# A change to a kernel

A Trainium2 kernel in raw Bass. Each change is traced through the code before it is run; then its result is given, and at the end why.

## The inputs

From the reference program:

~~~python
kernel_name = 'mk_adj_ffn_d1_adj_r2_2ec9cd'
~~~

The reference program's inputs, by name, type and shape:

~~~text
x: float32 [4096, 128]
adj: int32 [4096, 4096]
L0_gnn_inlayer2: float32 [4096, 128]
L0_gnn_W: float32 [128, 128]
L0_gnn_b: float32 [128]
L0_gnn_w1: float32 [128]
L0_gnn_b1: float32 [1]
L0_gnn_w2: float32 [128]
L0_gnn_b2: float32 [1]
L0_ffn_gate_w: float32 [128, 8]
L0_ffn_gate_b: float32 [8]
L0_ffn_W1: float32 [8, 128, 256]
L0_ffn_b1: float32 [8, 256]
L0_ffn_W2: float32 [8, 256, 128]
L0_ffn_b2: float32 [8, 128]
~~~

## The kernel

This version passes the check below. Parts that the changes do not touch are left out, as marked.

~~~python
from contextlib import ExitStack
import concourse.bass as bass
from concourse import mybir
P = 128
ALU = mybir.AluOpType
ACT = mybir.ActivationFunctionType
F32 = mybir.dt.float32
F16 = mybir.dt.float16
U8 = mybir.dt.uint8
U32 = mybir.dt.uint32
I32 = mybir.dt.int32
AX_X = mybir.AxisListType.X
# ... lines 13 to 16 left out
X_SCALE = 1024.0
W_SCALE = 256.0
C_SCALE = 64.0
ROUND = 2.0 ** 23
def gnn_moe_kernel(nc, x, adj, in2, gnn_w, gnn_b, gnn_w1, gnn_b1, gnn_w2, gnn_b2,
                   gate_w, gate_b, W1, b1, W2, b2, sorted_x, choice_y, out):
    N, D = x.shape
    E, _, H = W1.shape
    NK = N // P
    ST = 512
    NS = N // ST
    TS = ST // P
# ... lines 29 to 37 left out
    FC = H // P
    LAG = 2
    RW = D + 4
    TW = 256
    TP = TW // P
    XR = 12
# ... lines 44 to 54 stand in the diff
        def sb(name, shape, dt=F32):
            return ctx.enter_context(nc.sbuf_tensor(name, shape, dt))
        def sem(name):
            return ctx.enter_context(nc.semaphore(name))
        bank = ctx.enter_context(nc.psum_tensor("bank", [P, 8, 512], F32))
        maskT = sb("maskT", [P, 2, ST // 32, NB, 32, 4], U8)
        mask = sb("mask", [P, SLOTS, PS_, QJ], U8)
        g_row = sb("g_row", [P, N])
        Y = sb("Y", [P, NK, D])
        x2 = sb("x2", [P, NK, D])
        share1 = sb("share1", [P, N])
        rows = sb("rows", [P, NK, RW])
        share3 = sb("share3", [P, N])
# ... lines 68 to 73 left out
        row_id = rows[:, :, D].bitcast(I32)
# ... lines 75 to 128 left out
        b1T = sb("b1T", [P, E * FC])
        b2hl = sb("b2hl", [2, E * D], F16)
        upper = sb("upper", [2, 1])
        lower = sb("lower", [2, 1])
        ones16 = sb("ones16", [P, P], F16)
        scale16 = sb("scale16", [2, P], F16)
# ... lines 135 to 139 left out
        expert = sb("expert", [1, NT], I32)
# ... lines 141 to 145 left out
        xt = carve(XR * TP * RW).rearrange("p (r s w) -> p r s w", r=XR, s=TP)
        xt16 = xt.bitcast(F16)
        xt_id = xt.bitcast(I32)
        xtT = carve(2 * TW).bitcast(F16).rearrange("p (r v t) -> p r v t", r=2, v=2)
        h = carve(2 * FC * TW).rearrange("p (r f t) -> p r f t", r=2, f=FC)
        hh = carve(HR * FC * TW // 2).bitcast(F16).rearrange("p (r f t) -> p r f t", r=HR, f=FC)
        hl = carve(HR * FC * TW // 2).bitcast(F16).rearrange("p (r f t) -> p r f t", r=HR, f=FC)
# ... lines 153 to 159 stand in the diff
        lg = gr[:, 0:256].rearrange("p (n e) -> p n e", e=E)
        pr = gr[:, 256:512].rearrange("p (n e) -> p n e", e=E)
        code = gr[:, 512:768].rearrange("p (n e) -> p n e", e=E)
        sel1 = gr[:, 768:1024].rearrange("p (n e) -> p n e", e=E)
        sel2 = gr[:, 1024:1280].rearrange("p (n e) -> p n e", e=E)
        sels = gr[:, 768:1280].rearrange("p (v n e) -> p v n e", v=2, e=E)
        rowv = gr[:, 1280:1280 + 6 * NK].rearrange("p (v n) -> p v n", v=6)
        sel16 = gr[:, 1472:1600].bitcast(F16).rearrange("p (n e) -> p n e", e=E)
        place = gr[:, 1600:1856].rearrange("p (n e) -> p n e", e=E)
# ... lines 169 to 175 stand in the diff
        tend = gr[:, 2640:2648]
        cw = gr[:, 2960:2960 + (NK - HEAD * TS) * E].rearrange("p (n e) -> p n e", e=E)
        tile_e = gr[0:1, 2900:2900 + NT]
        past = gr[0:1, 2648:2648 + NT * E].rearrange("p (t e) -> p t e", e=E)
# ... lines 180 to 186 stand in the diff
        small_in = sem("small_in")
        late_in = sem("late_in")
# ... lines 189 to 196 left out
        dve_const = sem("dve_const")
        brep_done = sem("brep_done")
# ... lines 199 to 204 stand in the diff
        filled = sem("filled")
        g_copied = sem("g_copied")
# ... lines 207 to 224 left out
        wsplit = sem("wsplit")
        gate_split = sem("gate_split")
        whi_made = sem("whi_made")
# ... lines 228 to 233 left out
        oT_copied = sem("oT_copied")
        n_ready = sem("n_ready")
        post_step = sem("post_step")
# ... lines 237 to 244 left out
        x2_kept = sem("x2_kept")
# ... lines 246 to 251 left out
        xtc_ready = sem("xtc_ready")
# ... lines 253 to 257 left out
        cw_ready = sem("cw_ready")
        expert_ready = sem("expert_ready")
        ids_moved = sem("ids_moved")
        sorted_in = [sem(f"sorted_in{v}") for v in range(2)]
        xt_in = [sem(f"xt_in{i}") for i in range(XR)]
# ... lines 263 to 265 left out
        gelu_done = sem("gelu_done")
# ... lines 267 to 269 left out
        y_done = sem("y_done")
        y_out = [sem(f"y_out{i}") for i in range(YR)]
        dh_ready = sem("dh_ready")
        dgelu_done = sem("dgelu_done")
        dhigh_done = sem("dhigh_done")
        dlow_done = sem("dlow_done")
# ... lines 276 to 282 stand in the diff
        def need(eng, s, v):
            if not (isinstance(v, int) and v <= 0):
                eng.wait_ge(s, v)
# ... lines 286 to 289 left out
        adj_v = adj.rearrange("(t s i) (q j) -> t q i s j", s=ST // 32, i=32, q=Q)
        out_v = out.rearrange("(n t p) d -> n p t d", t=TS, p=P)
        sums = bank[:, 5:8:2, :].rearrange("p b (t c) -> p b t c", c=256)
        ROWS = (1, 2, 5, 6, 7, 4)
# ... lines 294 to 302 stand in the diff
            half = NK // 2
            sp.dma_start(W_sb[:], gnn_w).then_inc(small_in, 16)
            for v, src in enumerate((gnn_w1, gnn_w2)):
                sp.dma_start(w_col[:, v:v + 1], src.rearrange("(p a) -> p a", a=1)).then_inc(small_in, 16)
            for n in range(2):
                part = slice(n * half, (n + 1) * half)
                sp.dma_start(in2_j[:, part], by_k(in2)[:, part]).then_inc(in2_in[n], 16)
            sp.wait_ge(f1row_ready, NB)
            sp.dma_start(x2[:], x.rearrange("(n p) d -> p n d", p=P)).then_inc(xn_in, 16)
            sp.wait_ge(c_used, NK)
            sp.wait_ge(y_rows, NK + 1)
            sp.wait_ge(S_ready, 1)
# ... lines 315 to 327 stand in the diff
                        sp.wait_ge(s_in, 16 * HEAD * TS)
                    sp.wait_ge(turned, NS * NP)
                if t >= XR:
# ... lines 331 to 346 stand in the diff
            for s in range(HEAD + 1, NS):
                store_dense(s)
            sp.wait_ge(out_done, 16 * NS)
        @block.gpsimd
        def _(pool):
            pool.memset(lower[:], 1.0).then_inc(pool_step, 1)
# ... lines 353 to 370 left out
            pool.tensor_scalar(upper[:], lower[:], -1.0, 1.0, ALU.mult, ALU.add).then_inc(pool_step, 1)
# ... lines 372 to 389 left out
            def split(raw, hi, lo, done):
                n, splits[0] = splits[0], splits[0] + 1
                pool.tensor_scalar(raw, raw, W_SCALE, None, ALU.mult).then_inc(w_step, 1)
# ... lines 393 to 395 left out
                pool.tensor_tensor(lo, raw, hi, ALU.subtract).then_inc(done, 1)
# ... lines 397 to 409 left out
            pool.iota(row_id, [[P, NK]], base=0, channel_multiplier=1)
            pool.iota(tile_i[:], [[1, NT]], base=0, channel_multiplier=0).then_inc(pool_step, 1)
            pool.wait_ge(pool_step, 10)
# ... lines 413 to 430 stand in the diff
                                   ALU.subtract).then_inc(xlp_ready, 1)
            def place_row(v, n):
                pool.indirect_dma_start(out=sorted_x, out_offset=bass.IndirectOffsetOnAxis(ap=slot_i[:, v, n:n + 1].bitcast(U32), axis=0),
                                        in_=rows[:, n], in_offset=None).then_inc(sorted_in[v], 16)
# ... lines 435 to 441 stand in the diff
                for i in range(TP):
                    pool.indirect_dma_start(out=choice_y, out_offset=bass.IndirectOffsetOnAxis(ap=xt_id[:, t % XR, i, D:D + 1].bitcast(U32), axis=0),
                                            in_=y_sb[:, t % YR, i], in_offset=None).then_inc(y_out[t % YR], 16)
            for s in range(4, NS):
# ... lines 446 to 452 stand in the diff
                    pool.iota(fill[:, :, D].bitcast(I32), [[P, YR * TP]], base=2 * N, channel_multiplier=1).then_inc(fill_made, 1)
            low_rows(4)
# ... lines 455 to 462 left out
            pool.wait_ge(xs_ready, NS)
            pool.tensor_copy(x2[:, (NS - 1) * TS:NS * TS, :], xs[:]).then_inc(x2_kept, 1)
            for t in range(NT):
                place_choice(t)
# ... lines 467 to 478 stand in the diff
        @block.scalar
        def _(act):
# ... lines 481 to 486 left out
            for n, (dst, src) in enumerate(small):
                if len(src.shape) == 3:
                    src = src.rearrange("p a e -> p (a e)")
                act.dma_start(dst, src).then_inc(small_in if n < 1 else late_in, 16)
            act.wait_ge(dve_const, 1)
            in2T_t = in2T.rearrange("d (b e q a1 a0) -> d a0 e q b a1", a0=8, e=4, q=Q, b=NB)
            for b in range(NB):
                act.wait_ge(in2t_ready, b + 1)
                act.activation(in2T_t[:, b], bank[:, TURN[b % 4], :].rearrange("p (e q b a) -> p e q b a", e=4, q=Q, b=NB),
                               ACT.Copy).then_inc(in2t_act, 1)
            act.wait_ge(b1_ready, 1)
            act.activation(b1T[:], bank[:, 3, 0:E * FC], ACT.Copy).then_inc(b1_copied, 1)
            act.wait_ge(mv1_ready, 1)
            act.activation(sd1[:], mv1[:, :, 1], ACT.Sqrt, bias=eps[:]).then_inc(sd1_ready, 1)
            def normed(k0, k1):
                for k in range(k0, k1):
                    act.activation(xin[:, k], x_j[:, k], ACT.Identity, bias=nmrs[:, k:k + 1],
                                   scale=rs1[:, k:k + 1]).then_inc(xin_made, 1)
# ... lines 505 to 509 left out
            def g_part(b):
                act.wait_ge(f1row_ready, b + 1)
                act.activation(g_row[:, ST * b:ST * b + ST], bank[:, ROWS[b % len(ROWS)], :],
                               ACT.Exp, bias=bias_g[:], scale=STEEP).then_inc(grow_ready, 1)
            g_part(0)
            normed(NK // 2, NK)
            def post_a(s, par):
                act.wait_ge(c_used, s * NK + NK)
                act.activation(oT[:], bank[:, par, :], ACT.Copy).then_inc(oT_copied, 1)
            def post_b(s):
                act.wait_ge(xs_ready, s + 1)
                act.activation(x2[:, bass.ds(s * TS, TS), :], xs[:], ACT.Copy).then_inc(x2_kept, 1)
            def post_std(s):
                act.wait_ge(mv2_ready, s + 1)
                act.activation(sd2[:], mv2[:, :, 1], ACT.Sqrt, bias=eps2[:], scale=X_SCALE ** -2).then_inc(sd2_ready, 1)
            def post_c(s):
                if s < NS - 1:
                    act.wait_ge(x2_kept, s + 1)
# ... lines 528 to 530 left out
                for t in range(TS):
                    ins = act.activation(xn2[:, t], xs[:, t], ACT.Identity, bias=nmr[:, t:t + 1], scale=rs2[:, t:t + 1])
                ins.then_inc(xn2_ready, 1)
                act.wait_ge(xn2_ready, s + 1)
# ... lines 535 to 540 stand in the diff
            def route_exp(r):
                n0, n1 = GROUP[r]
                act.wait_ge(lgd_ready, r + 1)
                act.activation(pr[:, n0:n1], lg[:, n0:n1], ACT.Exp).then_inc(pr_ready, 1)
            def supertile(s, first=False, last=False):
                par = s % 2
                for p in range(STEPS):
                    if first:
                        for k in range(AHEAD + 4 * p, min(AHEAD + 4 * p + 4, NK)):
                            act.activation(Y[:, k, 0:D - 1], x_j[:, k, 0:D - 1], ACT.Identity, bias=nmru[:, k:k + 1],
# ... lines 551 to 558 stand in the diff
                        post_std(s - 1)
                    if p == 4 and not first:
                        post_c(s - 1)
                    if p == 5 and not first:
                        post_d(s - 1)
                    if p == 1 and s == 2:
# ... lines 565 to 570 stand in the diff
                g_part(b)
# ... lines 572 to 621 stand in the diff
            steps = [0, 0]
            def link(ins):
# ... lines 624 to 632 left out
            dve.tensor_scalar(b_rep, ones[:], b_col[:], None, ALU.mult).then_inc(brep_done, 1)
            dve.wait_ge(gc_done, 1)
            dve.tensor_copy(G12[:], bank[:, 4, 0:4]).then_inc(g_copied, 1)
# ... lines 636 to 652 left out
            for n in range(2):
                dve.wait_ge(xj_in[n], 64)
                last = stats(n * B1, (n + 1) * B1)
# ... lines 656 to 696 left out
            POST = 3
            def post_0(s):
                dve.wait_ge(oT_copied, s + 1)
                dve.tensor_scalar(empty[:], oT[:], 0.0, None, ALU.is_equal).then_inc(empty_ready, 1)
            def post_a(s):
                dve.wait_ge(n_ready, s + 1)
                dve.reciprocal(rinv[:].rearrange("p (b t) -> p b t", b=2), sums[:, :, :, D]).then_inc(rinv_ready, 1)
            def post_sum(s):
                dve.wait_ge(rinv_ready, s + 1)
                for t in range(TS):
                    own = x2[:, s * TS + t] if isinstance(s, int) else x2[:, bass.ds(s * TS + t, 1), :].squeeze(1)
                    ins = dve.scalar_tensor_tensor(xs[:, t], sums[:, t // 2, t % 2, 0:D], rinv[:, t:t + 1],
                                                   own, ALU.mult, ALU.add)
                ins.then_inc(xs_ready, 1)
            def post_b(s, n):
                if n == 0:
                    dve.wait_ge(xs_ready, s + 1)
                    for t in range(TS):
                        ins = dve.bn_stats(st2[:, t], xs[:, t])
                    ins.then_inc(post_step, 1)
                if n == 1:
                    for t in range(TS):
                        ins = dve.bn_aggr(mv2[:, t], st2[:, t])
                    ins.then_inc(mv2_ready, 1)
                if n == 2:
                    dve.wait_ge(sd2_ready, s + 1)
                    dve.reciprocal(rs2[:], sd2[:]).then_inc(post_step, 1)
                if n == 3:
                    dve.scalar_tensor_tensor(nmr[:], mv2[:, :, 0], -1.0, rs2[:], ALU.mult, ALU.mult).then_inc(nmr_ready, 1)
# ... lines 726 to 738 left out
            def route_a(r):
                n0, n1 = GROUP[r]
                dve.wait_ge(lg_kept, n1 // TS)
                L = lg[:, n0:n1, :]
                link(dve.tensor_reduce(rowv[:, 0, n0:n1], L, AX_X, ALU.max))
                tt(L, L, rowv[:, 0, n0:n1].unsqueeze(2).to_broadcast([P, n1 - n0, E]), ALU.subtract).then_inc(lgd_ready, 1)
            def route_b(r):
                n0, n1 = GROUP[r]
                g = n1 - n0
                L, Pr, code_, s1, s2 = (t[:, n0:n1, :] for t in (lg, pr, code, sel1, sel2))
                row = lambda v: rowv[:, v, n0:n1]
                tok = lambda v: row(v).unsqueeze(2).to_broadcast([P, g, E])
# ... lines 751 to 757 left out
                for chosen, t, top in ((s1, Pr, 4), (s2, L, 5)):
# ... lines 759 to 770 left out
                    if chosen is s1:
                        yield
                        dve.wait_ge(dve_step, done)
                        done = mark(dve.scalar_tensor_tensor(L, s1, -2.0, Pr, ALU.mult, ALU.add))
                        yield
                        dve.wait_ge(dve_step, done)
# ... lines 777 to 783 stand in the diff
                    dve.wait_ge(dve_step, done)
# ... lines 785 to 797 stand in the diff
                done = mark(dve.tensor_scalar(tcount, bank[:, 4, ST - E:ST], 1.0 / TW, 0.5 - 0.5 / TW, ALU.mult, ALU.add))
                yield
                dve.wait_ge(dve_step, done)
                done = mark(dve.tensor_scalar(tcount, tcount, ROUND, -ROUND, ALU.add, ALU.add))
# ... lines 802 to 821 left out
                dve.tensor_scalar(slot_i[:, :, n0:n1], slot[:, :, n0:n1], 0.0, None,
                                  ALU.add).then_inc(slot_ready, 1)
# ... lines 824 to 828 left out
                done = mark(dve.tensor_reduce(tile_e, past, AX_X, ALU.add))
                yield
                dve.wait_ge(dve_step, done)
                dve.tensor_scalar(expert[:], tile_e, float(E - 1), None,
# ... lines 833 to 839 stand in the diff
                    if k == 0:
                        dve.wait_ge(turned, (s + 1) * NP)
                    if k == 0:
                        dve.wait_ge(grow_ready, 1 if first else NB)
# ... lines 844 to 849 stand in the diff
                        at[:, par, :, k // 4, k % 4, :], ALU.max, ALU.min).then_inc(c_ready, 1)
                    if s == 1 and k == 2:
# ... lines 852 to 868 left out
                    if s == 2 and 16 <= k < 24:
# ... lines 870 to 874 left out
                        dve.wait_ge(whi_made, v + 1)
# ... lines 876 to 885 stand in the diff
                link(dve.tensor_reduce(all_rows[:], bank[:, 3, :].rearrange("p (e d) -> p d e", d=D), AX_X, ALU.add))
                link(dve.tensor_scalar(all_rows[:], all_rows[:], ident[:, D - 1:D], None, ALU.mult))
                link(dve.tensor_copy(all_h[:, 0:D], all_rows[:]))
# ... lines 889 to 900 stand in the diff
                dve.tensor_scalar(hh[:, t % HR], h[:, t % 2], C_SCALE, None, ALU.mult).then_inc(hh_done, 1)
            def low(t):
                dve.wait_ge(hh_done, t + 1)
# ... lines 904 to 955 stand in the diff
            pe.wait_ge(brep_done, 1)
            mm(bank[:, 4, 0:2], W_sb[:], w_col[:], start=True, stop=True)
            mm(bank[:, 4, 2:4], b_rep, w_col[:], start=True, stop=True).then_inc(gc_done, 1)
# ... lines 959 to 977 left out
            pe.transpose(bank[:, 3, 0:E * FC], b1_sb[:], ident[0:E * FC, 0:E * FC]).then_inc(b1_ready, 1)
# ... lines 979 to 990 left out
            def post_a(s):
                pe.wait_ge(all_ready, 1)
                pe.wait_ge(oT_copied, s + 1)
                for t in range(TS):
                    mm(sums[:, t // 2, t % 2, 0:D + 1], oT[:, P * t:P * t + P], back[:, 0:D + 1], start=True, stop=False)
                    if t == 0:
                        pe.wait_ge(empty_ready, s + 1)
                    mm(sums[:, t // 2, t % 2, 0:D + 1], empty[:, P * t:P * t + P], all_h[:], start=False, stop=False)
                    ins = mm(sums[:, t // 2, t % 2, 0:D + 1], empty[:, P * t:P * t + P], all_l[:], start=False, stop=True)
                ins.then_inc(n_ready, 1)
            def post_b(s):
                if s < HEAD + 1:
                    pe.wait_ge(xlp_ready, s + 1)
                else:
                    pe.wait_ge(xld_ready, s - HEAD)
                dst = bank[:, 5, :].bitcast(F16)
                for v in range(2):
                    for t in range(TS):
                        col = v * ST + P * t
                        ins = pe.transpose(dst[:, col:col + P], rows16[:, s * TS + t, v * D:v * D + D], ident16[:])
                ins.then_inc(xt_ready, 1)
            def post_c(s):
                pe.wait_ge(gate_split, 1)
                pe.wait_ge(xtc_ready, s + 1)
                for t in range(TS):
                    dst = bank[:, 7, 2 * E * t:2 * E * t + 2 * E]
# ... lines 1017 to 1019 left out
            def rank():
                n0, g = 0, HEAD * TS
# ... lines 1022 to 1031 left out
            def supertile(s, first=False, last=False):
                par = s % 2
                for k in range(NK):
                    if first:
                        pe.wait_ge(y_rows, k + 2)
                    pe.wait_ge(c_ready, s * NK + k + 1)
                    mm(bank[:, par, :], Y[:, k], c[:, k % CR], start=(k == 0), stop=(k == NK - 1)).then_inc(c_used, 1)
# ... lines 1039 to 1044 left out
                    if not first and k == 4:
                        post_a(s - 1)
                    if not first and k == 24:
# ... lines 1048 to 1054 stand in the diff
                row_sum(n)
# ... lines 1056 to 1068 stand in the diff
                        ins = pe.transpose(dst[:, col:col + P], xt16[:, t % XR, i, v * D:v * D + D], ident16[:])
# ... lines 1070 to 1119 stand in the diff
                for t in range(TS):
                    for f in range(FC):
                        y, wh, wl = dst[:, D * t:D * t + D], w2hl[:, FC * e + f, 0], w2hl[:, FC * e + f, 1]
                        hh_, hl_ = (w[:, r, f, P * t:P * t + P] for w in (hdh, hdl))
                        mm(y, hh_, wh, start=False, stop=False)
# ... lines 1125 to 1153 stand in the diff
    import numpy as np
    import concourse.bacc as bacc
# ... lines 1156 to 1158 left out
    for name in _INS:
        a = np.ascontiguousarray(inputs[name])
        arrays[f"in_{name}"] = a
        args.append(nc.dram_tensor(f"in_{name}", a.shape, mybir.dt.from_np(a.dtype), kind="ExternalInput").ap())
# ... lines 1163 to 1169 left out
~~~

## The check

Each version is built for the chip and then run in the instruction-level simulator with its race detector on. The run must end, and the outputs must be finite and agree with the reference within bounds. A version can fail by a data race, a semaphore race, a deadlock, NaN or inf, wrong values, a read of memory that it has not written, or a refusal by the build. The simulator fills memory that was never written with NaN and refuses most reads of bytes that still belong to an earlier tile.

## Change 1, to the kernel above

~~~diff
--- before.py
+++ after.py
@@ -44,11 +44,14 @@
     YR = 12
     HR = 3
     HRD = 3
+    GR = 3
     HEAD = 5
-    GROUP = ((0, HEAD * TS), (HEAD * TS, NK))
+    GROUP = ((0, HEAD * TS), (HEAD * TS, HEAD * TS + TS), (HEAD * TS + TS, NK))
     NT = (2 * HEAD * ST + E * (TW - 1)) // TW
     STEPS_D = [(s, e) for s in range(HEAD, NS) for e in range(E)]
     ND = len(STEPS_D)
+    ITEMS = [("dense", j) for j in range(E)] + [("tile", t) for t in range(NT)] + [("dense", j) for j in range(E, ND)]
+    FIRST = E
     assert D == P and NS % 2 == 0 and FC == 2 and SLOTS == 2 * NP and TP == 2
     assert sorted_x.shape == (NT * TW, RW) and choice_y.shape == (2 * N + YR * TP * P, D)
     with ExitStack() as ctx:
@@ -153,7 +156,7 @@
         y_sb = Y[:].rearrange("p k d -> p (k d)")[:, 0:YR * TP * D].rearrange("p (r s d) -> p r s d", r=YR, s=TP)
         at32 = maskT[:].rearrange("p a b c d e -> p (a b c d e)").bitcast(F32)
         yin = at32[:, 0:HEAD * 2 * ST].rearrange("p (s v t d) -> p s v t d", s=HEAD, v=2, t=TS)
-        hd = g_row[:, 0:2 * FC * ST].rearrange("p (r f t) -> p r f t", r=2, f=FC)
+        hd = g_row[:, 0:GR * FC * ST].rearrange("p (r f t) -> p r f t", r=GR, f=FC)
         hdh, hdl = (at32[:, HEAD * 2 * ST + v * HRD * FC * ST // 2:HEAD * 2 * ST + (v + 1) * HRD * FC * ST // 2].bitcast(F16).rearrange(
             "p (r f t) -> p r f t", r=HRD, f=FC) for v in range(2))
         gr = share1[:, :]
@@ -169,7 +172,7 @@
         picked = gr[:, 1856:2368].rearrange("p (v n e) -> p v n e", v=2, e=E)
         slot = gr[:, 2368:2432].rearrange("p (v n) -> p v n", v=2)
         slot_i = gr[:, 2432:2496].bitcast(I32).rearrange("p (v n) -> p v n", v=2)
-        share = gr[:, 2496:2560].rearrange("p (v n) -> p v n", v=2)
+        share = rows[:, 0:HEAD * TS, D + 1:D + 3].rearrange("p n v -> p v n")
         tcount = gr[:, 2560:2568]
         tprod = gr[:, 2568:2632].rearrange("p (a b) -> p a b", a=E)
         tbase = gr[:, 2632:2640]
@@ -180,7 +183,8 @@
         fill = share3[:, 0:YR * TP * RW].rearrange("p (n w) -> p n w", w=RW)
         xTd = [share3[:, w:w + ST].bitcast(F16).rearrange("p (v t) -> p v t", v=2) for w in (YR * TP * RW, 0, ST)]
         xT_of = lambda s: xT[:] if s < HEAD else xTd[s - HEAD]
-        b2_raw = gr[0:2, 3072:3072 + E * D]
+        b2_raw = gr[0:1, 3072:3072 + E * D]
+        b2_low = share3[0:1, YR * TP * RW:YR * TP * RW + E * D // 2].bitcast(F16)
         xin = in2_j
         in2T = x2[:, :, :].rearrange("p k d -> p (k d)")
         b_rep = c[:, 2, 2 * P:3 * P]
@@ -199,6 +203,8 @@
         gc_done = sem("gc_done")
         S_step = sem("S_step")
         b2_in = sem("b2_in")
+        b2_hi = sem("b2_hi")
+        b2_lo = sem("b2_lo")
         b2_split = sem("b2_split")
         ranks_const = sem("ranks_const")
         fill_made = sem("fill_made")
@@ -276,7 +282,6 @@
         d2_done = sem("d2_done")
         dadded = sem("dadded")
         yin_in = [sem(f"yin_in{i}") for i in range(HEAD)]
-        weighed = sem("weighed")
         first_added = sem("first_added")
         out_added = sem("out_added")
         out_done = sem("out_done")
@@ -294,9 +299,10 @@
         AHEAD = 8
         TURN = (0, 1, 2, 5)
         HB = (2, 4)
+        TX = 5
         YB = (6, 1)
-        HD = ((2, 3), (4, 5))
-        STD, LOGIT, EXP = 2, 7, 9
+        HD = ((2, 3), (4, 0))
+        CHOOSE = 12
         block = ctx.enter_context(nc.Block())
         @block.sync
         def _(sp):
@@ -315,13 +321,17 @@
             sp.wait_ge(adj_in[0], 64)
             sp.dma_start(w1raw, W1.rearrange("e d f -> d e f")).then_inc(w_in, 16)
             sp.dma_start(w2raw, W2.rearrange("e (c f) d -> f (e c) d", c=FC)).then_inc(w_in, 16)
-            for i in range(2):
-                sp.dma_start(b2_raw[i:i + 1], b2.rearrange("(a e) d -> a (e d)", a=1)).then_inc(b2_in, 16)
+            sp.dma_start(b2_raw, b2.rearrange("(a e) d -> a (e d)", a=1)).then_inc(b2_in, 16)
+            sp.wait_ge(b2_lo, 1)
+            sp.dma_start(b2hl[1:2], b2_low).then_inc(b2_split, 16)
             sp.wait_ge(fill_made, 1)
             sorted_p = sorted_x.rearrange("(n p) w -> p n w", p=P)
             for n0 in range(0, NT * TP, YR * TP):
                 n1 = min(n0 + YR * TP, NT * TP)
                 sp.dma_start(sorted_p[:, n0:n1], fill[:, 0:n1 - n0]).then_inc(filled, 16)
+            def store_dense(s):
+                sp.wait_ge(dadded, (s - HEAD + 1) * E)
+                sp.dma_start(out_v[s], x2[:, s * TS:s * TS + TS, :]).then_inc(out_done, 16)
             for t in range(NT):
                 if t == 0:
                     for s_in in sorted_in:
@@ -331,16 +341,14 @@
                     sp.wait_ge(y_out[(t - XR) % YR], 16 * TP * ((t - XR) // YR + 1))
                 sp.dma_start(xt[:, t % XR].rearrange("p s w -> p (s w)"),
                              sorted_x[TW * t:TW * t + TW].rearrange("(p s) w -> p (s w)", s=TP)).then_inc(xt_in[t % XR], 16)
+                if t == XR:
+                    store_dense(HEAD)
             choice_v = choice_y[0:2 * N].rearrange("(v n t p) d -> n v p t d", v=2, t=TS, p=P)
             for t in range(NT - YR, NT):
                 sp.wait_ge(y_out[t % YR], 16 * TP * (t // YR + 1))
             for s in range(HEAD):
                 for v in range(2):
                     sp.dma_start(yin[:, s, v], choice_v[s, v]).then_inc(yin_in[s], 16)
-            def store_dense(s):
-                sp.wait_ge(dadded, (s - HEAD + 1) * E)
-                sp.dma_start(out_v[s], x2[:, s * TS:s * TS + TS, :]).then_inc(out_done, 16)
-            store_dense(HEAD)
             for s in range(HEAD):
                 sp.wait_ge(out_added, s + 1)
                 sp.dma_start(out_v[s], x2[:, s * TS:s * TS + TS, :]).then_inc(out_done, 16)
@@ -413,18 +421,6 @@
             pool.tensor_copy(before16[:], before32[:])
             pool.tensor_copy(tile_no[:], tile_i[:]).then_inc(ranks_const, 1)
             load_adj(3, 1)
-            def split_b2():
-                pool.wait_ge(b2_in, 32)
-                pool.tensor_scalar(b2_raw, b2_raw, W_SCALE, None, ALU.mult).then_inc(S_step, 1)
-                pool.wait_ge(S_step, 1)
-                pool.tensor_copy(b2hl[:], b2_raw).then_inc(S_step, 1)
-                pool.wait_ge(S_step, 2)
-                pool.tensor_tensor(b2_raw, b2_raw, b2hl[:], ALU.subtract).then_inc(S_step, 1)
-                pool.wait_ge(S_step, 3)
-                pool.tensor_scalar(b2_raw, b2_raw, lower[:], None, ALU.mult)
-                pool.tensor_scalar(b2hl[:], b2hl[:], upper[:], None, ALU.mult).then_inc(S_step, 1)
-                pool.wait_ge(S_step, 4)
-                pool.tensor_tensor(b2hl[:], b2_raw, b2hl[:], ALU.add).then_inc(b2_split, 1)
             def low_rows(s):
                 pool.wait_ge(xtok_ready, s + 1)
                 pool.tensor_tensor(rows16[:, s * TS:s * TS + TS, D:2 * D], xn2[:], rows16[:, s * TS:s * TS + TS, 0:D],
@@ -435,7 +431,8 @@
             def second_ids():
                 n1 = GROUP[0][1]
                 pool.wait_ge(sorted_in[0], 16 * n1)
-                pool.tensor_scalar(row_id[:, 0:n1], row_id[:, 0:n1], float(N), None, ALU.add).then_inc(ids_moved, 1)
+                pool.tensor_scalar(row_id[:, 0:n1], row_id[:, 0:n1], float(N), None, ALU.add)
+                pool.tensor_copy(share[:, 0], share[:, 1]).then_inc(ids_moved, 1)
                 pool.wait_ge(ids_moved, 1)
             def place_choice(t):
                 pool.wait_ge(y_done, t + 1)
@@ -446,7 +443,6 @@
                 low_rows(s - 4)
                 load_adj(s, s % 2)
                 if s == 5:
-                    split_b2()
                     pool.wait_ge(wsplit, 2)
                     pool.memset(fill, 0.0).then_inc(pool_step, 1)
                     pool.wait_ge(pool_step, 11)
@@ -467,12 +463,6 @@
             for s in range(HEAD):
                 part = slice(s * TS, s * TS + TS)
                 pool.wait_ge(yin_in[s], 32)
-                for v in range(2):
-                    for i in range(TS):
-                        ins = pool.tensor_scalar(yin[:, s, v, i], yin[:, s, v, i], share[:, v, s * TS + i:s * TS + i + 1], None,
-                                                 ALU.mult)
-                ins.then_inc(weighed, 1)
-                pool.wait_ge(weighed, s + 1)
                 pool.tensor_tensor(yin[:, s, 0], yin[:, s, 0], yin[:, s, 1], ALU.add).then_inc(first_added, 1)
                 pool.wait_ge(first_added, s + 1)
                 pool.tensor_tensor(x2[:, part], x2[:, part], yin[:, s, 0], ALU.add).then_inc(out_added, 1)
@@ -535,6 +525,8 @@
                 act.activation(rows16[:, s * TS:s * TS + TS, 0:D], xn2[:], ACT.Copy).then_inc(xtok_ready, 1)
             def post_d(s):
                 act.wait_ge(xt_ready, s + 1)
+                if s == HEAD:
+                    act.wait_ge(b2_split, 16)
                 if s == HEAD + 1:
                     act.wait_ge(filled, 48)
                 act.activation(xT_of(s).rearrange("p v t -> p (v t)"), bank[:, 5, :].bitcast(F16), ACT.Copy).then_inc(xtc_ready, 1)
@@ -551,8 +543,8 @@
                                            scale=ru[:, k:k + 1]).then_inc(y_rows, 1)
                     if p == 0 and not first:
                         post_a(s - 1, 1 - par)
-                    if p == 0 and s == HEAD + 1:
-                        route_exp(0)
+                    if p == 0 and s > HEAD:
+                        route_exp(s - HEAD - 1)
                     if p == 2 and not first:
                         post_b(s - 1)
                     if p == 3 and not first:
@@ -565,6 +557,8 @@
                         act.wait_ge(w_in, 32)
                         act.activation(w1h[:], w1raw, ACT.Copy, scale=W_SCALE).then_inc(whi_made, 1)
                         act.activation(w2hl[:, :, 0, :], w2raw, ACT.Copy, scale=W_SCALE).then_inc(whi_made, 1)
+                        act.wait_ge(b2_in, 16)
+                        act.activation(b2hl[0:1], b2_raw, ACT.Copy, scale=W_SCALE).then_inc(b2_hi, 1)
             act.wait_ge(y_rows, AHEAD + 1)
             supertile(0, first=True)
             for b in range(1, NB):
@@ -572,50 +566,50 @@
             for s in range(1, NS):
                 supertile(s)
             post_a(NS - 1, 1)
-            act.wait_ge(expert_ready, 1)
             experts = []
             def copy_x(t):
                 act.wait_ge(turned_x, t + 1)
                 need(act, h_ready, t - 1)
-                act.activation(xtT[:, t % 2].rearrange("p v t -> p (v t)"), bank[:, 0, 0:TW].bitcast(F16),
+                act.activation(xtT[:, t % 2].rearrange("p v t -> p (v t)"), bank[:, TX, 0:TW].bitcast(F16),
                                ACT.Copy).then_inc(xtT_ready, 1)
             def gelu(t):
                 act.wait_ge(h_ready, t + 1)
                 need(act, hl_done, t - 1)
                 for f in range(FC):
-                    ins = act.activation(h[:, t % 2, f], bank[:, HB[t % 2], TW * f:TW * f + TW], ACT.Gelu,
+                    ins = act.activation(h[:, t % 2, f], bank[:, HB[(FIRST + t) % 2], TW * f:TW * f + TW], ACT.Gelu,
                                          bias=b1T[:, bass.ds(experts[t] * FC + f, 1)], scale=1.0 / (X_SCALE * W_SCALE))
                 ins.then_inc(gelu_done, 1)
             def gelu_dense(j):
+                e = STEPS_D[j][1]
                 for f in range(FC):
                     act.wait_ge(dh_ready, FC * j + f + 1)
-                    need(act, dlow_done, j - 1)
-                    act.activation(hd[:, j % 2, f], bank[:, HD[j % 2][f], :], ACT.Gelu,
-                                   bias=b1T[:, FC * STEPS_D[j][1] + f:FC * STEPS_D[j][1] + f + 1],
-                                   scale=1.0 / (X_SCALE * W_SCALE)).then_inc(dgelu_done, 1)
+                    need(act, dlow_done, j + 1 - GR)
+                    act.activation(hd[:, j % GR, f], bank[:, HD[ITEMS.index(("dense", j)) % 2][f], :], ACT.Gelu,
+                                   bias=b1T[:, FC * e + f:FC * e + f + 1], scale=1.0 / (X_SCALE * W_SCALE)).then_inc(dgelu_done, 1)
             def high_dense(j):
                 act.wait_ge(dgelu_done, FC * (j + 1))
                 need(act, d2_done, j + 1 - HRD)
-                act.activation(hdh[:, j % HRD], hd[:, j % 2], ACT.Copy, scale=C_SCALE).then_inc(dhigh_done, 1)
-            for t in range(NT):
-                experts.append(act.value_load(expert[0:1, t:t + 1], min_val=0, max_val=E - 1))
-                if t == 0:
-                    copy_x(0)
-                if t + 1 < NT:
-                    copy_x(t + 1)
-                gelu(t)
-                if t == STD:
+                act.activation(hdh[:, j % HRD], hd[:, j % GR], ACT.Copy, scale=C_SCALE).then_inc(dhigh_done, 1)
+            for i, (kind, m) in enumerate(ITEMS):
+                if i + 1 < len(ITEMS) and ITEMS[i + 1] == ("tile", 0):
+                    act.wait_ge(expert_ready, 1)
+                if i + 1 < len(ITEMS) and ITEMS[i + 1][0] == "tile":
+                    copy_x(ITEMS[i + 1][1])
+                if kind == "tile":
+                    experts.append(act.value_load(expert[0:1, m:m + 1], min_val=0, max_val=E - 1))
+                    gelu(m)
+                else:
+                    gelu_dense(m)
+                if i > 0 and ITEMS[i - 1][0] == "dense":
+                    high_dense(ITEMS[i - 1][1])
+                if i == 2:
                     post_std(NS - 1)
-                if t == STD + 2:
+                if i == 3:
                     post_c(NS - 1)
-                if t == STD + 4:
+                if i == 6:
                     post_d(NS - 1)
-                if t == EXP:
-                    route_exp(1)
-            for j in range(ND):
-                gelu_dense(j)
-                if j > 0:
-                    high_dense(j - 1)
+                if i == CHOOSE:
+                    route_exp(2)
             high_dense(ND - 1)
         @block.vector
         def _(dve):
@@ -777,7 +771,7 @@
                         done = mark(dve.tensor_reduce(row(5), L, AX_X, ALU.max))
                 yield
                 dve.wait_ge(dve_step, done)
-                if r == 1:
+                if r > 0:
                     dve.reciprocal(row(0), row(1))
                     done = mark(tt(s1, s1, s2, ALU.add))
                     yield
@@ -785,13 +779,13 @@
                     done = mark(tt(Pr, Pr, s1, ALU.mult))
                     yield
                     dve.wait_ge(dve_step, done)
-                    dve.scalar_tensor_tensor(cw, Pr, 1.0 / (C_SCALE * W_SCALE), tok(0), ALU.mult, ALU.mult).then_inc(cw_ready, 1)
+                    dve.scalar_tensor_tensor(cw[:, n0 - HEAD * TS:n1 - HEAD * TS], Pr, 1.0 / (C_SCALE * W_SCALE), tok(0), ALU.mult, ALU.mult).then_inc(cw_ready, 1)
                     return
                 tt(sel16[:, n0:n1, :], s1, s2, ALU.add).then_inc(sel_ready, 1)
                 done = mark(dve.reciprocal(row(0), row(1)))
                 yield
                 dve.wait_ge(dve_step, done)
-                dve.scalar_tensor_tensor(share[:, :, n0:n1], rowv[:, 4:6, n0:n1], 1.0 / (C_SCALE * W_SCALE),
+                dve.scalar_tensor_tensor(share, rowv[:, 4:6, n0:n1], 1.0 / (C_SCALE * W_SCALE),
                                          row(0).unsqueeze(1).to_broadcast([P, 2, g]), ALU.mult, ALU.mult)
                 yield
                 dve.wait_ge(rank_ready, r + 1)
@@ -833,7 +827,7 @@
                                   ALU.min).then_inc(expert_ready, 1)
             BN = (12, 13, 17, 18)
             TURNS = (15, 20, 24, 28)
-            routers = [route_b(r) for r in range(2)]
+            routers = [route_b(r) for r in range(3)]
             def supertile(s, first=False, last=False):
                 par = s % 2
                 for k in range(NK):
@@ -844,6 +838,8 @@
                     need(dve, c_used, s * NK + k - CR + 1)
                     if not first and k in (BN[1], BN[3]):
                         dve.wait_ge(post_step, (s - 1) * POST + (1 if k == BN[1] else 2))
+                    if s == HEAD + 1 and (4 <= k < 10 or k >= 13):
+                        next(routers[0], None)
                     dve.scalar_tensor_tensor(
                         c[:, k % CR].rearrange("p (s i) -> p s i", i=32),
                         g_row[:, s * ST:s * ST + ST].rearrange("p (s i) -> p s i", i=32), r_col[:, k:k + 1],
@@ -876,10 +872,17 @@
                         ins = dve.scalar_tensor_tensor(lo, raw, W_SCALE, hi, ALU.mult, ALU.subtract)
                         if k % 4 == 3:
                             ins.then_inc(wsplit, 1)
-                    if s == HEAD + 1 and k == 1:
+                    if s == 2 and k == 24:
+                        dve.wait_ge(b2_hi, 1)
+                        dve.scalar_tensor_tensor(b2_low, b2_raw, W_SCALE, b2hl[0:1], ALU.mult, ALU.subtract).then_inc(b2_lo, 1)
+                    if s == HEAD + 1 and k == 0:
                         route_a(0)
-                    if s == HEAD + 1 and (6 <= k < 19 or k >= 23) or last:
+                    if s == HEAD + 1 and (3 <= k < 10 or k >= 13):
                         next(routers[0], None)
+                    if last and k == 0:
+                        route_a(1)
+                    if last and k >= 5:
+                        next(routers[1], None)
             def mean_rows():
                 dve.wait_ge(S_ready, 1)
                 dve.wait_ge(pool_const, 1)
@@ -889,12 +892,6 @@
                 dve.tensor_tensor(all_l[:, 0:D], all_rows[:], all_h[:, 0:D], ALU.subtract).then_inc(all_ready, 1)
             for s in range(NS):
                 supertile(s, first=(s == 0), last=(s == NS - 1))
-            post_0(NS - 1)
-            post_a(NS - 1)
-            post_sum(NS - 1)
-            post_b(NS - 1, 0)
-            dve.wait_ge(post_step, (NS - 1) * POST + 1)
-            post_b(NS - 1, 1)
             def high(t):
                 dve.wait_ge(gelu_done, t + 1)
                 need(dve, ffn2_done, t + 1 - HR)
@@ -904,52 +901,65 @@
                 dve.scalar_tensor_tensor(hl[:, t % HR], h[:, t % 2], C_SCALE, hh[:, t % HR], ALU.mult,
                                          ALU.subtract).then_inc(hl_done, 1)
             def evict(t):
-                both = bank[:, YB[t % 2], :].rearrange("p (s v d) -> p s d v", s=TP, v=2)
                 dve.wait_ge(ffn2_done, t + 1)
                 need(dve, y_out[t % YR], 16 * TP * (t // YR))
-                dve.tensor_reduce(y_sb[:, t % YR], both, AX_X, ALU.add).then_inc(y_done, 1)
+                for i in range(TP):
+                    ins = dve.tensor_scalar(y_sb[:, t % YR, i], bank[:, YB[(FIRST + t) % 2], D * i:D * i + D],
+                                            xt[:, t % XR, i, D + 1:D + 2], None, ALU.mult)
+                ins.then_inc(y_done, 1)
             def low_dense(j):
                 dve.wait_ge(dhigh_done, j + 1)
-                dve.scalar_tensor_tensor(hdl[:, j % HRD], hd[:, j % 2], C_SCALE, hdh[:, j % HRD], ALU.mult,
+                dve.scalar_tensor_tensor(hdl[:, j % HRD], hd[:, j % GR], C_SCALE, hdh[:, j % HRD], ALU.mult,
                                          ALU.subtract).then_inc(dlow_done, 1)
             def add_dense(j):
                 s, e = STEPS_D[j]
                 dve.wait_ge(d2_done, j + 1)
                 need(dve, dadded, j)
+                if j % E == 0:
+                    dve.wait_ge(cw_ready, 1 if j == 0 else 2)
+                    dve.wait_ge(x2_kept, s + 1)
                 for i in range(TS):
                     n = s * TS + i
-                    ins = dve.scalar_tensor_tensor(x2[:, n], bank[:, YB[j % 2], D * i:D * i + D],
+                    ins = dve.scalar_tensor_tensor(x2[:, n], bank[:, YB[ITEMS.index(("dense", j)) % 2], D * i:D * i + D],
                                                    cw[:, n - HEAD * TS, e:e + 1], x2[:, n], ALU.mult, ALU.add)
                 ins.then_inc(dadded, 1)
-            for t in range(NT):
-                high(t)
-                if t >= LAG:
-                    evict(t - LAG)
-                low(t)
-                if t == STD + 1:
+            def finish(item):
+                if item[0] == "tile":
+                    evict(item[1])
+                else:
+                    add_dense(item[1])
+            post_0(NS - 1)
+            for i, (kind, m) in enumerate(ITEMS):
+                if i == 1:
+                    post_a(NS - 1)
+                    post_sum(NS - 1)
+                    post_b(NS - 1, 0)
+                if i > 0 and ITEMS[i - 1][0] == "dense":
+                    low_dense(ITEMS[i - 1][1])
+                if i == 1:
+                    dve.wait_ge(post_step, (NS - 1) * POST + 1)
+                    post_b(NS - 1, 1)
+                if kind == "tile":
+                    high(m)
+                if i >= LAG:
+                    finish(ITEMS[i - LAG])
+                if kind == "tile":
+                    low(m)
+                if i == 3:
                     post_b(NS - 1, 2)
                     dve.wait_ge(post_step, (NS - 1) * POST + 2)
                     post_b(NS - 1, 3)
-                if t == STD + 2:
+                if i == 4:
                     post_c(NS - 1)
-                if t == LOGIT + 1:
+                if i == 8:
                     post_d(NS - 1)
-                if t == EXP:
-                    route_a(1)
-                if t > EXP:
-                    next(routers[1], None)
-            dve.wait_ge(cw_ready, 1)
-            dve.wait_ge(x2_kept, NS)
-            for j in range(ND):
-                if j > 0:
-                    low_dense(j - 1)
-                if j < LAG:
-                    evict(NT - LAG + j)
-                else:
-                    add_dense(j - LAG)
+                if i == CHOOSE:
+                    route_a(2)
+                if i > CHOOSE:
+                    next(routers[2], None)
             low_dense(ND - 1)
-            for j in range(ND - LAG, ND):
-                add_dense(j)
+            for item in ITEMS[-LAG:]:
+                finish(item)
         @block.tensor
         def _(pe):
             mm = pe.matmul
@@ -1048,7 +1058,7 @@
                         post_b(s - 1)
                     if not first and k == 27:
                         post_c(s - 1)
-                    if s == HEAD + 1 and k == 20:
+                    if s == HEAD + 1 and k == 11:
                         rank()
             pe.wait_ge(b1_copied, 1)
             for n in range(4):
@@ -1056,13 +1066,15 @@
             for s in range(NS):
                 supertile(s, first=(s == 0), last=(s == NS - 1))
             pe.wait_ge(wsplit, 2)
-            pe.wait_ge(b2_split, 1)
-            pe.wait_ge(expert_ready, 1)
+            pe.wait_ge(b2_split, 16)
+            pe.wait_ge(b2_hi, 1)
             experts = []
             def turn_x(t):
                 pe.wait_ge(xt_in[t % XR], 16 * (t // XR + 1))
+                if t == 0:
+                    pe.wait_ge(xtc_ready, NS)
                 need(pe, xtT_ready, t)
-                dst = bank[:, 0, 0:TW].bitcast(F16)
+                dst = bank[:, TX, 0:TW].bitcast(F16)
                 for v in range(2):
                     for i in range(TP):
                         col = v * TW + P * i
@@ -1070,50 +1082,62 @@
                 ins.then_inc(turned_x, 1)
             w1h_, w1l_, w2_, b2_ = (w.rearrange("p a b -> p (a b)") for w in
                                     (w1h[:], w1l[:], w2hl[:].rearrange("p c v d -> p c (v d)"), b2hl[:].unsqueeze(1)))
-            def ffn1(t):
+            def gelu_of(item):
+                if item[0] == "tile":
+                    pe.wait_ge(gelu_done, item[1] + 1)
+                else:
+                    pe.wait_ge(dgelu_done, FC * (item[1] + 1))
+            def added(item):
+                if item[0] == "tile":
+                    pe.wait_ge(y_done, item[1] + 1)
+                else:
+                    pe.wait_ge(dadded, item[1] + 1)
+            def ffn1(i, t):
                 e = experts[t]
                 pe.wait_ge(xtT_ready, t + 1)
-                need(pe, gelu_done, t - 1)
+                if i >= 2:
+                    gelu_of(ITEMS[i - 2])
                 for f in range(FC):
-                    dst = bank[:, HB[t % 2], TW * f:TW * f + TW]
+                    dst = bank[:, HB[i % 2], TW * f:TW * f + TW]
                     wh, wl = (w[:, bass.ds(e * H + P * f, P)] for w in (w1h_, w1l_))
                     mm(dst, wh, xtT[:, t % 2, 0], start=(f == 0), stop=False)
                     mm(dst, wh, xtT[:, t % 2, 1], start=False, stop=False)
                     ins = mm(dst, wl, xtT[:, t % 2, 0], start=False, stop=(f == 1))
                 ins.then_inc(h_ready, 1)
-            def ffn2(t):
+            def ffn2(i, t):
                 e, r = experts[t], t % HR
-                dst = bank[:, YB[t % 2], :].rearrange("p (s v d) -> p s (v d)", s=TP, v=2)
-                if t == 1:
-                    pe.wait_ge(oT_copied, NS)
-                need(pe, y_done, t - 1)
+                dst = bank[:, YB[i % 2], 0:TP * D]
+                if i >= 2:
+                    added(ITEMS[i - 2])
                 pe.wait_ge(hl_done, t + 1)
+                mm(dst.rearrange("p (s d) -> p s d", d=D), scale16[:],
+                   b2_[:, bass.ds(e * D, D)].unsqueeze(1).to_broadcast([2, TP, D]), start=True, stop=False)
                 for f in range(FC):
-                    w2 = w2_[:, bass.ds(e * (FC * 2 * D) + f * 2 * D, 2 * D)]
-                    w2h = w2_[:, bass.ds(e * (FC * 2 * D) + f * 2 * D, D)]
-                    for i in range(TP):
-                        mm(dst[:, i], hh[:, r, f, P * i:P * i + P], w2, start=(f == 0 and i == 0), stop=False)
-                        mm(dst[:, i, 0:D], hl[:, r, f, P * i:P * i + P], w2h, start=False, stop=False)
-                ins = mm(dst[:, :, 0:D], scale16[:], b2_[:, bass.ds(e * D, D)].unsqueeze(1).to_broadcast([2, TP, D]),
-                         start=False, stop=True)
+                    w2h, w2l = (w2_[:, bass.ds(e * (FC * 2 * D) + (2 * f + v) * D, D)] for v in range(2))
+                    for k in range(TP):
+                        y = dst[:, D * k:D * k + D]
+                        hh_, hl_ = (w[:, r, f, P * k:P * k + P] for w in (hh, hl))
+                        mm(y, hh_, w2h, start=False, stop=False)
+                        mm(y, hh_, w2l, start=False, stop=False)
+                        ins = mm(y, hl_, w2h, start=False, stop=(f == FC - 1 and k == TP - 1))
                 ins.then_inc(ffn2_done, 1)
-            def ffn1_dense(j):
+            def ffn1_dense(i, j):
                 s, e = STEPS_D[j]
-                if j < 2:
-                    pe.wait_ge(gelu_done, NT)
-                need(pe, dgelu_done, FC * (j - 1))
+                if i >= 2:
+                    gelu_of(ITEMS[i - 2])
                 for f in range(FC):
                     wh, wl = w1h[:, e, P * f:P * f + P], w1l[:, e, P * f:P * f + P]
-                    dst, x = bank[:, HD[j % 2][f], :], xT_of(s)
+                    dst, x = bank[:, HD[i % 2][f], :], xT_of(s)
                     mm(dst, wh, x[:, 0], start=True, stop=False)
                     mm(dst, wh, x[:, 1], start=False, stop=False)
                     mm(dst, wl, x[:, 0], start=False, stop=True).then_inc(dh_ready, 1)
-            def ffn2_dense(j):
+            def ffn2_dense(i, j):
                 e, r = STEPS_D[j][1], j % HRD
-                dst = bank[:, YB[j % 2], :]
-                if j < 2:
-                    pe.wait_ge(y_done, NT)
-                need(pe, dadded, j - 1)
+                dst = bank[:, YB[i % 2], :]
+                if i >= 2:
+                    added(ITEMS[i - 2])
+                if i == 1:
+                    pe.wait_ge(oT_copied, NS)
                 pe.wait_ge(dlow_done, j + 1)
                 mm(dst.rearrange("p (t d) -> p t d", d=D), scale16[:],
                    b2hl[:, e * D:e * D + D].unsqueeze(1).to_broadcast([2, TS, D]), start=True, stop=False)
@@ -1125,29 +1149,33 @@
                         mm(y, hh_, wl, start=False, stop=False)
                         ins = mm(y, hl_, wh, start=False, stop=(t == TS - 1 and f == FC - 1))
                 ins.then_inc(d2_done, 1)
-            for t in range(NT):
-                experts.append(pe.value_load(expert[0:1, t:t + 1], min_val=0, max_val=E - 1))
-                if t == 0:
-                    turn_x(0)
-                if t + 1 < NT:
-                    turn_x(t + 1)
-                ffn1(t)
-                if t >= LAG:
-                    ffn2(t - LAG)
-                if t == 0:
+            def second(i):
+                kind, m = ITEMS[i]
+                if kind == "tile":
+                    ffn2(i, m)
+                else:
+                    ffn2_dense(i, m)
+            for i, (kind, m) in enumerate(ITEMS):
+                if i + 1 < len(ITEMS) and ITEMS[i + 1][0] == "tile":
+                    t = ITEMS[i + 1][1]
+                    if t == 0:
+                        pe.wait_ge(expert_ready, 1)
+                    experts.append(pe.value_load(expert[0:1, t:t + 1], min_val=0, max_val=E - 1))
+                    turn_x(t)
+                if kind == "tile":
+                    ffn1(i, m)
+                else:
+                    ffn1_dense(i, m)
+                if i == 0:
                     post_a(NS - 1)
-                if t == STD + 3:
+                if i >= LAG:
+                    second(i - LAG)
+                if i == 5:
                     post_b(NS - 1)
-                if t == LOGIT:
+                if i == 6:
                     post_c(NS - 1)
-            for j in range(ND):
-                ffn1_dense(j)
-                if j < LAG:
-                    ffn2(NT - LAG + j)
-                else:
-                    ffn2_dense(j - LAG)
-            for j in range(ND - LAG, ND):
-                ffn2_dense(j)
+            for i in range(len(ITEMS) - LAG, len(ITEMS)):
+                second(i)
 _INS = ["x", "adj", "L0_gnn_inlayer2", "L0_gnn_W", "L0_gnn_b", "L0_gnn_w1", "L0_gnn_b1", "L0_gnn_w2", "L0_gnn_b2",
         "L0_ffn_gate_w", "L0_ffn_gate_b", "L0_ffn_W1", "L0_ffn_b1", "L0_ffn_W2", "L0_ffn_b2"]
 def kernel(**inputs):
~~~

### Trace

1. Hunks in order.
 - Constants: GR=3; GROUP has three parts, (0,20), (20,24), (24,32); ITEMS and FIRST=8 added.
 - `hd` is now `g_row[:, 0:3072]`, three slots.
 - `share` moves from `gr` into columns D+1 and D+2 of `rows`, n<20.
 - `b2_raw` has one partition; `b2_low` is `share3` 3168:3680. Semaphores b2_hi and b2_lo are added, `weighed` is dropped.
 - Banks: TX=5, HD=((2,3),(4,0)); CHOOSE=12.
 - SP: one b2 load, a b2_lo wait, a DMA to `b2hl[1:2]`; `store_dense(HEAD)` moves to t==12.
 - Pool: `split_b2` and the weighting go; `second_ids` also copies share.
 - ACT: b2 high part at s==2, b2_split wait in `post_d(5)`, three route_exp calls, ITEMS loop.
 - DVE: routers re-timed, b2 low part, weighting in `evict`, ITEMS loop.
 - PE: rank at k==11, ITEMS loop, `ffn2` starts with the bias and splits its matmuls.

2. Sizes. NK=32, NS=8, TS=4 and D=128; E=8 follows from the 256-column logits over 32 tiles. NT=(5120+2040)//256=27 and ND=24. ITEMS has 8+27+16=51 entries: tiles at i=8..34, dense 8..23 at i=35..50. Tile parity (FIRST+t)%2 equals i%2, and `ITEMS.index` gives i, so ACT, DVE and PE name the same banks.

3. Does `hd` overwrite live `g_row`? Supertile 7 reads 3584:4096, and the new end is 3072. `gelu_dense(0)` also follows `post_a(7)`, which waits c_used 256, hence every DVE read of `g_row` and `at`. The `at32` pieces are 0:5120 for yin and 5120:8192 for hdh and hdl, disjoint. These close.

4. Does `b2_low` land on something live? `pool.wait_ge(wsplit, 2)` before the fill memset suggests raw weights sit in `share3`. The low part is written at s==2, k==24, after DVE's k=16..23 splits, which waited whi_made 2. So ACT's and DVE's reads precede it. DVE waits b2_hi 1, SP waits b2_lo 1, and the DMA fills partition 1. The memset stops at 3168. The next writer of 3168:3680 is `post_d(5)`, behind `act.wait_ge(b2_split, 16)`. PE waits both b2_split 16 and b2_hi 1. SP blocks until s=2, and its next wait is fill_made at s=5, so nothing earlier depends on it.

5. `share` in `rows`. Router 0 writes both columns before slot_ready, on the in-order DVE queue. The v=0 scatter carries share 0 in D+1. `second_ids` waits sorted_in[0] at 320, adds N and copies share 1 into D+1, then v=1 waits ids_moved. ACT's rows16 writes at that time are for s≥5, n≥20, which is disjoint. Padding rows come from zeroed `fill`, giving weight 0. Whether D+3 was initialised is in omitted lines, but that column is not newly consumed.

6. `evict` multiplies PSUM by `xt[..., D+1:D+2]`, an fp32 [P,1] SBUF scalar, legal on DVE. xt_in is waited by PE in `turn_x`, whose chain leads to ffn2_done. Reuse of xt waits y_out, which follows y_done on the last multiply. The weights contain 1/(C_SCALE*W_SCALE), so removing Pool's multiply leaves the same sum.

7. Routers. Router 0 formerly had 13 calls at k=6..18, then resumed at k=23. Now k=3 gives one and k=4..9 give two each, again 13, then it resumes at k=13, with PE's rank at k=11. Rank needs no c beyond k=11 or so, so a rank_ready wait from k=13 can be met. After the pause 38 calls remain, against 9+32=41 before. The exact yield count is in omitted lines. The printed tail plus about 25 omitted lines cannot hold near 38 yields.
 Router 1: the old r==1 generator finished within 17 calls (t=10..26); the new has 27 at k=5..31. Router 2 has 38. `cw` receives 0:4 and 4:12, matching shapes. `add_dense(0)` needs cw_ready 1; j=8 and 16 need 2.

8. route_a waits lg_kept 5, 6, 8. PE's `post_c(5)` is at k==27 of s=6, before k=0 of s=7. The last logits are made at i=6, stored at i=8, used at i=12. ACT's route_exp(2), also at i=12, follows its gelu there, so DVE reaches route_a.

9. First ITEMS trips. i=0: PE runs ffn1_dense(0) in banks 2,3, then post_a(7). DVE waits n_ready at i=1; ACT computes high_dense(0) at i=1, then low_dense(0). At i=2 PE does second(0) with dlow_done 1, and DVE adds after x2_kept 6.
 i=3: ACT runs gelu_dense(3), high_dense(2), then post_c(7), which needs DVE's nmr at i=3. DVE needs dhigh_done 3 and d2_done 2, both issued before. No cycle.
 i=4 gives xld_ready 2, i=5 PE post_b(7), i=6 ACT post_d(7) and PE post_c(7). Its wait on xtc_ready 8 depends on dh_ready of item 6 and other PE work such as `post_b(7)`, already issued, and on earlier DVE work.

10. Bank reuse. Bank 0 in ffn1_dense(1): its last reader is ACT's `post_a(6)`, and PE's own `post_a(6)` waited oT_copied 7. Bank 4 was read by router 0 in s=6, before the c_ready values PE takes in s=7. Bank 1 is guarded by oT_copied 8. Bank 5 is shared by sums, transposes and turn_x: `if t == 0: pe.wait_ge(xtc_ready, NS)` holds turn_x(0) at i=7 until post_d has read it; later turns wait xtT_ready.

11. Item change. i=7: ACT waits expert_ready and copies tile 0 after turn_x(0). i=8: ACT gelu(0), then high_dense(7); DVE low_dense(7), high(0), finish(6), low(0). PE ffn1 waits item 6's gelu. Middle, i=20: tile 12 uses bank 2, with added(ITEMS[16]) guarding bank 6 for second(18). Last: DVE low_dense(22) at i=50 serves second(49); low_dense(23) serves second(50). The rings of three are guarded by dlow_done j-2 and d2_done j-2.

12. `ffn2` opens with a start=True bias matmul over all 256 columns and P partitions. It clears the bank × quadrants written and everything after adds, as the Trainium skill's PSUM page describes. No other group shares that bank then.

13. SP at t==12 waits dadded 8, reached at DVE i=9, using no later load. Stores total 1+5+2=8, matching out_done 128. x2_kept is raised by ACT and Pool, but Pool's increment follows xs_ready 8. That follows ACT's `post_a(7)`, itself after ACT's x2_kept 7 wait, so the wait for 6 cannot be met by Pool's increment.

14. Weighing: no fault is established. The riskiest new access is `b2_low` in `share3`, closed by DVE order after the splits and by `act.wait_ge(b2_split, 16)`. The omitted router yields and rank banks leave some doubt. A pass is expected.

Verdict before the run: it passes the check (chance of passing: 80 in 100).

### Result

The version failed with a data race.

~~~text
RaceCondition: Single-core race (core 0)
WRITE(share3) without proper synchronization with prior op READ(share3) which is DVE instruction #244, but this WRITE is only synchronized with DVE instructions through #238.
Prior Instruction I-2240 : DVE TensorScalarPtr wait:S[whi_made]>=2 out=[dt.float16@w2hl_set+2176:[[4096, 128], [256, 4], [1, 128]]] in=[dt.float32@share3_set+3072:[[4096, 128], [1, 512]], 256, dt.float16@w2hl_set+2048:[[4096, 128], [256, 4], [1, 128]]] op0=AluOpType.mult reverse0=False op1=AluOpType.subtract reverse1=False apply_transpose=False is_tensor_scalar_addr=False is_scalar_tensor_tensor=True is_tensor_tensor_scan=False negate_second_output=False 
Current Instruction I-2250 : DVE TensorScalarPtr wait:S[b2_hi]>=1 out=[dt.float16@share3_set+6336:[[8192, 1], [1, 1024]]] in=[dt.float32@share1_set+3072:[[4096, 1], [1, 1024]], 256, dt.float16@b2hl_set:[[1024, 1], [1, 1024]]] op0=AluOpType.mult reverse0=False op1=AluOpType.subtract reverse1=False apply_transpose=False is_tensor_scalar_addr=False is_scalar_tensor_tensor=True is_tensor_tensor_scan=False negate_second_output=False  update:S[b2_lo]++1
~~~

## Trying a fix

The message sets a DVE write of `share3` against DVE's earlier read #244; the write is synchronized only through #238. I-2250 is the `b2_low` instruction at s=2, k=24: fp16 offset 6336 is fp32 column 3168, so it writes 3168:3680 of partition 0. I-2240, a weight split, reads 3072:3584, which overlaps. Its `whi_made` wait orders ACT's reads, and `b2_hi` orders ACT's high part; neither shows that DVE's own split has completed. Step 4 took queue order for that. The new placement of `b2_low` set it off. A repair that keeps `b2_low` in these columns must wait for the splits' completion. `wsplit` is raised at k=19 and k=23, so 2 covers all eight, including the likely 3584:4096 piece. The wait belongs before the write. The other printed reuses checked, `hd`, `hdl` and `xTd`, have cross-engine chains.

~~~diff
--- before.py
+++ after.py
@@ -874,4 +874,5 @@
                             ins.then_inc(wsplit, 1)
                     if s == 2 and k == 24:
+                        dve.wait_ge(wsplit, 2)
                         dve.wait_ge(b2_hi, 1)
                         dve.scalar_tensor_tensor(b2_low, b2_raw, W_SCALE, b2hl[0:1], ALU.mult, ALU.subtract).then_inc(b2_lo, 1)
~~~

The second `wsplit` increment sits on the k=23 split, already issued before k=24, so the wait can be met and orders the `b2_low` write after every raw-weight read. It adds no increment and no storage. The remaining risk is a second fault hidden behind this early one: left-out router yields, initialisation of the `rows` columns that now hold `share`, or the new item order. The printed counts for these agree, so a pass is more likely than not. Chance of passing: 79 in 100.

The patched version passed the check.

The pass confirms the missing completion wait as the cause and shows that no second fault stood behind it in this check; the patched version was not run on a chip. The patch cures the fault: it adds a real wait and keeps every part of the change. It gives up only DVE's freedom to start `b2_low` before the k=23 split completes. The same instruction could instead be placed later, still behind `wsplit` 2.

## Why change 1 failed

The deciding rule comes from the message: between DVE compute instructions, issue order does not count as completion. Before the change the b2 split ran on Pool in `gr`, and Pool's fill memset waited `wsplit` 2.

Harm on a chip is doubtful. The Trainium skill's VectorE page measures stale same-engine read-after-write, removed by one intervening DVE op. This is write-after-read with an op between, which those runs did not measure. Likely only the checker objects.

The trace in hindsight. Step 4 reached the right buffer and the right pair, then closed wrongly: "So ACT's and DVE's reads precede it." For DVE's own reads, issue order was taken as completion order.

The printed code showed the gap. `wsplit` is the completion signal of those reads, and Pool waits `wsplit` 2 before `pool.memset(fill, 0.0)` on the same buffer. The new DVE writer had no such wait.

Step 14 repeats the error by naming "DVE order after the splits" as the closing line. Step 5 also names "the in-order DVE queue", but it holds: there `slot_ready` on a later DVE instruction gives Pool its signal, and the patched version keeps that code. The router counts 13, 38, 27 and 38 in step 7 recount correctly.

To carry over. When a change puts a new DVE write into a buffer that earlier DVE instructions read, look for an explicit drain between them, or for a wait on a semaphore raised by the last of those reads, or by a later compute instruction on that engine. Queue position does not satisfy this race check, and a wait on another engine's work does so only if that engine had by then waited, directly or through other engines, for those DVE reads or for a later DVE compute instruction or drain.
